# A change to a kernel

A Trainium2 kernel in Tile for eight cores. Each change is traced through the code before it is run; then its result is given, and at the end why.

## The inputs

From the reference program:

~~~python
kernel_name = 'mk_seq_preln_d1_jaxref_r4_40e712'
~~~

The reference program's inputs, by name, type and shape, before any split over the cores:

~~~text
L0_attn_x: bfloat16 [8, 512, 256]
L0_attn_ln1_w: bfloat16 [256]
L0_attn_ln1_b: bfloat16 [256]
L0_attn_q_w: bfloat16 [64, 256]
L0_attn_q_b: bfloat16 [64]
L0_attn_k_w: bfloat16 [64, 256]
L0_attn_k_b: bfloat16 [64]
L0_attn_v_w: bfloat16 [256, 256]
L0_attn_v_b: bfloat16 [256]
L0_attn_o_w: bfloat16 [256, 256]
L0_attn_o_b: bfloat16 [256]
L0_attn_ln2_w: bfloat16 [256]
L0_attn_ln2_b: bfloat16 [256]
L0_attn_f1_w: bfloat16 [1024, 256]
L0_attn_f1_b: bfloat16 [1024]
L0_attn_f2_w: bfloat16 [256, 1024]
L0_attn_f2_b: bfloat16 [256]
L0_ffn_W_fc: bfloat16 [1024, 256]
L0_ffn_ln_w: bfloat16 [1024]
L0_ffn_ln_b: bfloat16 [1024]
L0_ffn_W_proj: bfloat16 [256, 1024]
~~~

## The kernel

This version passes the check below.

~~~python
from contextlib import ExitStack
import concourse.bass as bass
import concourse.tile as tile
from concourse import mybir
from concourse.libnrt import get_dma_mask_from_physical, logical_to_physical_core_id
FP = mybir.dt.float32
BF = mybir.dt.bfloat16
ACT = mybir.ActivationFunctionType
ALU = mybir.AluOpType
AX = mybir.AxisListType
PSUM = bass.MemoryType.PSUM
GROUP = [list(range(8))]
EPS = 1e-5
CORES = ("core_a", "core_b", "hbm")
def input_shard_spec():
    return {
        "L0_attn_x": (CORES, None, None),
        "L0_attn_f1_w": (CORES, None),
        "L0_attn_f1_b": (CORES,),
        "L0_attn_f2_w": (None, CORES),
        "L0_ffn_W_fc": (CORES, None),
        "L0_ffn_W_proj": (None, CORES),
        "L0_ffn_ln_w": (CORES,),
        "L0_ffn_ln_b": (CORES,),
    }
def kernel(tc, ins, outs):
    nc = tc.nc
    with (
        tc.tile_pool(name="const", bufs=1) as cp,
        tc.tile_pool(name="work", bufs=2) as wp,
        tc.tile_pool(name="ptr", bufs=2, space=PSUM) as ptr,
        tc.tile_pool(name="pmm", bufs=4, space=PSUM) as pmm,
        tc.tile_pool(name="psm", bufs=2, space=PSUM) as psm,
    ):
        body(tc, nc, ins, outs, cp, wp, ptr, pmm, psm)
class InOrder:
    def __init__(self, tc, eng):
        self.tc, self.eng, self.last = tc, eng, None
    def pin(self, ins):
        if self.last is not None:
            self.tc.add_manual_dep(
                ins.ins, self.last.ins.name,
                mybir.DependencyInfo(mybir.DependencyClass.NoSync, mybir.DependencyReason.DATA),
                reason="keep_in_program_order",
            )
        self.last = ins
        return ins
    def __getattr__(self, name):
        f = getattr(self.eng, name)
        def call(*a, **k):
            return self.pin(f(*a, **k))
        return call
def body(tc, nc, ins, outs, cp, wp, ptr, pmm, psm):
    out = outs[0]
    x = ins["L0_attn_x"]
    g = lambda n: ins["L0_attn_" + n]
    V, S, G, T, Y = (InOrder(tc, e) for e in (nc.vector, nc.scalar, nc.gpsimd, nc.tensor, nc.sync))
    plan = []
    st8 = {}
    def at(t, fn, *a):
        plan.append((t, len(plan), fn, a))
    ident = cp.tile([128, 128], BF, name="ident")
    G.memset(ident[:], 1.0)
    G.affine_select(out=ident[:], in_=ident[:], compare_op=ALU.is_equal, fill=0.0, base=0,
                    pattern=[[1, 128]], channel_multiplier=-1)
    nhalf = cp.tile([128, 4], FP, name="nhalf")
    V.memset(nhalf[:], -0.5)
    ones = cp.tile([128, 128], BF, name="ones")
    V.memset(ones[:], 1.0)
    onesf = cp.tile([128, 128], FP, name="onesf")
    V.memset(onesf[:], 1.0)
    vt = cp.tile([128, 4, 257], BF, name="vt")
    V.memset(vt[:, :, 256:257], 1.0)
    m2f = cp.tile([128, 261], FP, name="m2f")
    V.memset(m2f[:].bitcast(BF)[:, 512:514], 1.0)
    xs = cp.tile([128, 4, 256], BF, name="xs")
    xsrc = x[0, :, :].rearrange("(c p) d -> p c d", p=128)
    ow = cp.tile([128, 2, 256], BF, name="ow")
    vw = cp.tile([128, 2, 256], BF, name="vw")
    qk = cp.tile([128, 256], BF, name="qk")
    f1n = cp.tile([128, 256], BF, name="f1n")
    f2n = cp.tile([128, 2, 128], BF, name="f2n")
    fpn = cp.tile([128, 2, 256], BF, name="fpn")
    obr = cp.tile([128, 256], BF, name="obr")
    f2br = cp.tile([128, 256], BF, name="f2br")
    va = cp.tile([128, 5], BF, name="va")
    vo = cp.tile([128, 2], BF, name="vo")
    vb = cp.tile([128, 5], BF, name="vb")
    vc = cp.tile([128, 2], BF, name="vc")
    def col(t, i, v, n, eng):
        eng.dma_start(t[:, i:i + n], v[:].rearrange("(k p) -> p k", k=n))
    with nc.allow_non_contiguous_dma(reason="vector columns"):
        Y.dma_start(xs[:, 0, :], xsrc[:, 0, :])
        Y.dma_start(qk[0:64, :], g("q_w")[:, :])
        Y.dma_start(qk[64:128, :], g("k_w")[:, :])
        Y.dma_start(ow[:], g("o_w")[:, :].rearrange("(k p) d -> p k d", p=128))
        Y.dma_start(vw[:], g("v_w")[:, :].rearrange("(k p) d -> p k d", p=128))
        Y.dma_start(xs[:, 1, :], xsrc[:, 1, :])
        Y.dma_start(f1n[:], g("f1_w")[:, :])
        Y.dma_start(f2n[:], g("f2_w")[:, :].rearrange("(k p) h -> p k h", p=128))
        col(vb, 0, g("ln2_w"), 2, Y)
        col(vb, 2, g("ln2_b"), 2, Y)
        col(vb, 4, g("f1_b"), 1, Y)
        Y.dma_start(xs[:, 2:4, :], xsrc[:, 2:4, :])
        Y.dma_start(fpn[:, 0, :], ins["L0_ffn_W_fc"][:, :])
        Y.dma_start(fpn[:, 1, :].rearrange("p (k h) -> p k h", k=2),
                    ins["L0_ffn_W_proj"][:, :].rearrange("(k p) h -> p k h", p=128))
        Y.dma_start(obr[:], g("o_b")[:].unsqueeze(0).to_broadcast([128, 256]))
        col(vc, 0, ins["L0_ffn_ln_w"], 1, Y)
        col(vc, 1, ins["L0_ffn_ln_b"], 1, Y)
        Y.dma_start(f2br[:], g("f2_b")[:].unsqueeze(0).to_broadcast([128, 256]))
        col(va, 0, g("ln1_w"), 2, G)
        col(va, 2, g("ln1_b"), 2, G)
        G.dma_start(va[0:64, 4:5], g("q_b")[:].unsqueeze(1))
        G.dma_start(va[64:128, 4:5], g("k_b")[:].unsqueeze(1))
    mask = cp.tile([128, 128], BF, name="mask")
    identf = cp.tile([128, 128], FP, name="identf")
    def mk_mask():
        G.affine_select(out=mask[:], in_=ones[:], compare_op=ALU.is_ge, fill=0.0, base=0,
                        pattern=[[1, 128]], channel_multiplier=-1)
    gs = cp.tile([128, 2], FP, name="gs")
    gr = cp.tile([128, 8, 2], FP, name="gr")
    m1f = cp.tile([128, 257], FP, name="m1f")
    w12f = cp.tile([128, 8, 257], FP, name="w12f")
    w34f = cp.tile([128, 8, 261], FP, name="w34f")
    m1, w12, m2, w34 = (t[:].bitcast(BF) for t in (m1f, w12f, m2f, w34f))
    o = [cp.tile([128, 256], BF, name=f"o{c}") for c in range(4)]
    every = [cp.tile([128, 8, 256], BF, name=f"every{c}") for c in range(4)]
    vaf = cp.tile([128, 6], FP, name="vaf")
    vbf = cp.tile([128, 5], FP, name="vbf")
    vcf = cp.tile([128, 2], FP, name="vcf")
    qkT = cp.tile([128, 2, 128], BF, name="qkT")
    woT = cp.tile([128, 2, 256], BF, name="woT")
    wvo = cp.tile([128, 2, 256], BF, name="wvo")
    vbo = cp.tile([1, 256], BF, name="vbo")
    def four(shape, dt, nm, n=4):
        return [cp.tile(shape, dt, name=f"{nm}{c}") for c in range(n)]
    xn = four([128, 256], BF, "xn")
    y0 = four([128, 256], BF, "y0")
    xf = four([128, 256], BF, "xf")
    y1 = four([128, 256], FP, "y1")
    res = four([128, 256], FP, "res")
    hn = four([128, 256], BF, "hn")
    x1 = four([128, 256], FP, "x1")
    x1l = four([128, 256], FP, "x1l")
    zn = four([128, 256], BF, "zn")
    xnT = four([128, 2, 128], BF, "xnT")
    hnT = four([128, 2, 256], BF, "hnT", 2)
    znT = four([128, 2, 256], BF, "znT", 2)
    phq = four([64, 128], BF, "phq")
    phk = four([64, 128], BF, "phk")
    g1 = four([128, 8, 256], BF, "g1", 2)
    g2 = four([128, 8, 256], BF, "g2", 2)
    g2s = four([128, 8, 256], BF, "g2s", 2)
    mv0 = four([128, 2], FP, "mv0")
    mv1 = four([128, 2], FP, "mv1")
    mv2 = four([128, 2], FP, "mv2")
    tt = four([128, 4], FP, "tt")
    rs = four([128, 5], FP, "rs")
    csr = cp.tile([128, 256], FP, name="csr")
    lbr = cp.tile([128, 256], FP, name="lbr")
    with ExitStack() as stack:
        def enter():
            st8["cc"] = stack.enter_context(tc.collective(
                replica_groups=GROUP, sems=7,
                shared_outs=[gr[:], w12f[:], w34f[:]] + [e[:] for e in every]))
            for one in st8["cc"].barrier_signals:
                if one.engine == mybir.EngineType.Pool:
                    tc.add_manual_dep(one, G.last.ins.name,
                                      mybir.DependencyInfo(mybir.DependencyClass.NoSync, mybir.DependencyReason.DATA),
                                      reason="keep_in_program_order")
        def bcast(i, dst, src):
            cc = st8["cc"]
            inc = cc.remote_dma_broadcast_einops(dst, src, remote_sem=cc.sems[i], repeat="R p f -> S p R f")
            G.pin(cc.last_trigger)
            cc.wait_inc(cc.sems[i], inc, acquire=[dst])
        def power(c, i):
            G.tensor_tensor(rs[c][:, i:i + 1], tt[c][:, i:i + 1], nhalf[:, 0:1], ALU.pow)
        def bn(src, nm, c):
            st = st8["bn", nm, c] = wp.tile([128, 6], FP, name="bn" + nm, bufs=4)
            V.bn_stats(st[:], src)
        def ag(mv, nm, c, i, m_=1.0, a_=EPS):
            V.bn_aggr(mv[:], st8["bn", nm, c][:])
            V.tensor_scalar(tt[c][:, i:i + 1], mv[:, 1:2], m_, a_, ALU.mult, ALU.add)
        def va_cast():
            V.tensor_copy(vaf[:, 0:5], va[:])
            V.tensor_scalar(vaf[:, 5:6], va[:, 4:5], 1.0, None, ALU.add)
        def vb_cast():
            V.tensor_copy(vbf[:], vb[:])
        def vc_cast():
            V.tensor_copy(vcf[:], vc[:])
        def vo_load():
            with nc.allow_non_contiguous_dma(reason="vector columns"):
                col(vo, 0, g("v_b"), 2, G)
        def tr2(src):
            p = ptr.tile([128, 2, 128], BF, name="p", tag="tr")
            for k in range(2):
                T.transpose(p[:, k, :], src(k), ident[:])
            return p
        def wo_t(k):
            st8["wo", k] = tr2(lambda m: ow[:, m, k * 128:(k + 1) * 128])
        def wo_e(k):
            S.copy(woT[:, k, :].rearrange("p (m f) -> p m f", m=2), st8["wo", k][:])
        def qk_t():
            st8["qk"] = tr2(lambda k: qk[:, k * 128:(k + 1) * 128])
        def qk_e():
            S.copy(qkT[:], st8["qk"][:])
        def wvo_m():
            for d in range(2):
                p = st8["wvo", d] = pmm.tile([128, 256], FP, name="pw", tag="mm")
                for k in range(2):
                    T.matmul(p[:], vw[:, k, d * 128:(d + 1) * 128], woT[:, k, :], start=k == 0, stop=k == 1)
        def wvo_e():
            S.copy(wvo[:, 0, :], st8["wvo", 0][:])
            V.tensor_copy(wvo[:, 1, :], st8["wvo", 1][:])
        def vbo_m():
            pb = st8["vbo"] = psm.tile([1, 256], FP, name="pb", tag="sm")
            for k in range(2):
                T.matmul(pb[:], vo[:, k:k + 1], woT[:, k, :], start=k == 0, stop=k == 1)
        def vbo_e():
            S.copy(vbo[:], st8["vbo"][:])
        def bn0(c):
            bn(xs[:, c, :], "a", c)
        def ag0(c):
            ag(mv0[c], "a", c, 0, 1.0 + EPS, EPS * EPS)
        def ag0b(c):
            V.tensor_scalar(tt[c][:, 1:2], mv0[c][:, 1:2], EPS, None, ALU.add)
        def xn_(c):
            V.tensor_scalar(xn[c][:], xs[:, c, :], mv0[c][:, 0:1], rs[c][:, 0:1], ALU.subtract, ALU.mult)
        def nm_(c):
            V.tensor_scalar(rs[c][:, 4:5], mv0[c][:, 0:1], rs[c][:, 1:2], -1.0, ALU.mult, ALU.mult)
        def y0_(c):
            S.activation(y0[c][:], xs[:, c, :], ACT.Identity, bias=rs[c][:, 4:5], scale=rs[c][:, 1:2])
        def y0_add(c):
            G.tensor_tensor(y0[c][:], y0[c][:], obr[:], ALU.add)
        def xf_add(c):
            G.tensor_tensor(xf[c][:], xs[:, c, :], f2br[:], ALU.add)
        def xn_t(c):
            st8["xn", c] = tr2(lambda k: xn[c][:, k * 128:(k + 1) * 128])
        def xn_e(c):
            p = st8["xn", c]
            V.tensor_scalar(xnT[c][:, 0, :], p[:, 0, :], vaf[:, 0:1], vaf[:, 2:3], ALU.mult, ALU.add)
            S.activation(xnT[c][:, 1, :], p[:, 1, :], ACT.Identity, bias=vaf[:, 3:4], scale=vaf[:, 1:2])
        def qk_m(c):
            pq = st8["pq", c] = pmm.tile([128, 128], FP, name="pq", tag="mm")
            for k in range(2):
                T.matmul(pq[:], qkT[:, k, :], xnT[c][:, k, :], start=k == 0, stop=k == 1)
        def exp_(c):
            pq = st8["pq", c]
            e = st8["e", c] = wp.tile([128, 128], BF, name="e", bufs=4)
            S.activation(e[:], pq[:], ACT.Exp, bias=vaf[:, 4:5])
            z = st8["z", c] = wp.tile([128, 128], BF, name="z", bufs=4)
            S.activation(z[:], pq[:], ACT.Identity, bias=vaf[:, 5:6])
        def phi_(c):
            e, z = st8["e", c], st8["z", c]
            V.scalar_tensor_tensor(phq[c][:], e[0:64, :], 1.0, z[0:64, :], ALU.min, ALU.max)
            V.scalar_tensor_tensor(phk[c][:], e[64:128, :], 1.0, z[64:128, :], ALU.min, ALU.max)
        def v_m(c):
            p = st8["pv", c] = pmm.tile([128, 256], FP, name="pv", tag="mm")
            for k in range(2):
                T.matmul(p[:], xnT[c][:, k, :], wvo[:, k, :], start=k == 0, stop=False)
            T.matmul(p[:], ones[0:1, 0:128], vbo[:], start=False, stop=True)
        def v_e(c):
            S.copy(vt[:, c, 0:256], st8["pv", c][:])
        def sc_m(c):
            ps = st8["ps", c] = pmm.tile([128, 4, 128], FP, name="ps", tag="mm")
            for j in range(c, -1, -1):
                T.matmul(ps[:, j, :], phk[j][:], phq[c][:], start=True, stop=True)
        def sc_e(c):
            ps = st8["ps", c]
            sc = st8["sc", c] = wp.tile([128, 4, 128], BF, name="sc", bufs=4)
            V.tensor_tensor(sc[:, c, :], ps[:, c, :], mask[:], ALU.mult)
            if c:
                S.copy(sc[:, 0:c, :], ps[:, 0:c, :])
        def av_m(c):
            sc = st8["sc", c]
            pa = st8["pa", c] = pmm.tile([128, 257], FP, name="pa", tag="mm")
            for j in range(c + 1):
                T.matmul(pa[:], sc[:, j, :], vt[:, j, :], start=j == 0, stop=j == c)
        def den_(c):
            pa = st8["pa", c]
            d = st8["den", c] = wp.tile([128, 2], FP, name="den", bufs=4)
            V.tensor_scalar(d[:, 0:1], pa[:, 256:257], 1e-6, None, ALU.add)
            V.reciprocal(d[:, 1:2], d[:, 0:1])
        def y1_(c):
            V.scalar_tensor_tensor(y1[c][:], st8["pa", c][:, 0:256], st8["den", c][:, 1:2], y0[c][:], ALU.mult, ALU.add)
        def bn1(c):
            bn(y1[c][:], "b", c)
        def ag1(c):
            ag(mv1[c], "b", c, 2)
        def res_(c):
            G.tensor_tensor(res[c][:], xf[c][:], y1[c][:], ALU.add)
        def hn_(c):
            V.tensor_scalar(hn[c][:], y1[c][:], mv1[c][:, 0:1], rs[c][:, 2:3], ALU.subtract, ALU.mult)
        def hn_t(c):
            st8["hn", c] = tr2(lambda k: hn[c][:, k * 128:(k + 1) * 128])
        def hn_e(c):
            S.copy(hnT[c // 2][:, :, (c % 2) * 128:(c % 2 + 1) * 128], st8["hn", c][:])
        def f1_t():
            st8["f1"] = tr2(lambda k: f1n[:, k * 128:(k + 1) * 128])
        def f1_e():
            u = st8["f1u"] = wp.tile([128, 2, 128], BF, name="f1u")
            S.copy(u[:], st8["f1"][:])
        def f1_s():
            for k in range(2):
                V.tensor_scalar(m1[:, k * 128:(k + 1) * 128], st8["f1u"][:, k, :], vbf[:, k:k + 1], None, ALU.mult)
        def f1_b():
            pb = st8["f1b"] = psm.tile([128, 1], FP, name="pb", tag="sm")
            for k in range(2):
                T.matmul(pb[:], st8["f1u"][:, k, :], vb[:, 2 + k:3 + k], start=k == 0, stop=k == 1)
        def f1_bv():
            V.tensor_tensor(m1f[:, 256:257], st8["f1b"][:], vbf[:, 4:5], ALU.add)
        def f2_t():
            st8["f2"] = tr2(lambda m: f2n[:, m, :])
        def f2_e():
            S.copy(m1[:, 256:512].rearrange("p (m f) -> p m f", m=2), st8["f2"][:])
        def gamma_sum():
            for i in range(2):
                j = wp.tile([128, 256], BF, name="junk")
                S.activation(j[:], fpn[:, i, :], ACT.Abs, accum_out=gs[:, i:i + 1])
        def q_g():
            gt = st8["gt"] = wp.tile([128, 2], FP, name="gt")
            V.tensor_reduce(gt[:], gr[:].rearrange("p r a -> p a r"), axis=AX.X, op=ALU.add)
        def q_gm():
            gt = st8["gt"]
            pg = st8["pg"] = psm.tile([128, 2], FP, name="pg", tag="sm")
            T.matmul(pg[:], onesf[:], gt[:], start=True, stop=True)
        def q_q():
            pg = st8["pg"]
            th = wp.tile([128, 2, 2], FP, name="th")
            n = 0.5 / (1024 * 256)
            V.tensor_scalar(th[:, 0, :], pg[:], n, 0.5e-6, ALU.mult, ALU.add)
            V.tensor_scalar(th[:, 1, :], pg[:], -n, -0.5e-6, ALU.mult, ALU.add)
            a = wp.tile([128, 2, 256], BF, name="a")
            q = st8["q"] = wp.tile([128, 2, 256], BF, name="q")
            for i in range(2):
                V.tensor_scalar(a[:, i, :], fpn[:, i, :], th[:, 1, i:i + 1], None, ALU.is_lt)
                V.scalar_tensor_tensor(q[:, i, :], fpn[:, i, :], th[:, 0, i:i + 1], a[:, i, :], ALU.is_gt, ALU.subtract)
        def q_t():
            q = st8["q"]
            st8["q0"] = tr2(lambda k: q[:, 0, k * 128:(k + 1) * 128])
            st8["q1"] = tr2(lambda k: q[:, 1, k * 128:(k + 1) * 128])
        def q_e():
            S.copy(m2[:, 0:256].rearrange("p (m f) -> p m f", m=2), st8["q0"][:])
            pu = st8["pu"] = wp.tile([128, 2, 128], BF, name="pu")
            V.tensor_copy(pu[:], st8["q1"][:])
            V.tensor_scalar(m2[:, 256:512].rearrange("p (m f) -> p m f", m=2), pu[:], vcf[:, 0:1], None, ALU.mult)
        def q_c():
            pc = st8["pc"] = psm.tile([128, 2, 2], FP, name="pc", tag="sm")
            for m in range(2):
                T.matmul(pc[:, m, :], st8["pu"][:, m, :], vc[:], start=True, stop=True)
        def q_cv():
            V.tensor_copy(m2f[:, 257:261], st8["pc"][:].rearrange("p a b -> p (a b)"))
        def identf_():
            V.tensor_copy(identf[:], ident[:])
        def rows_v():
            ct = st8["ct"] = wp.tile([128, 4], FP, name="ct")
            V.tensor_reduce(ct[:], w34f[:, :, 257:261].rearrange("p r a -> p a r"), axis=AX.X, op=ALU.add)
        def rows_m():
            ct = st8["ct"]
            pr = st8["pr"] = psm.tile([128, 2, 2, 128], FP, name="pr", tag="sm")
            for t in range(2):
                for m in range(2):
                    T.matmul(pr[:, t, m, :], ct[:, 2 * m + t:2 * m + t + 1].to_broadcast([128, 128]), identf[:],
                             start=True, stop=True)
        def rows_e():
            S.copy(csr[:], st8["pr"][:, 0, :, :].rearrange("p a b -> p (a b)"))
            S.copy(lbr[:], st8["pr"][:, 1, :, :].rearrange("p a b -> p (a b)"))
        def f1_up(h, b):
            p = st8["pf", h, b] = pmm.tile([128, 256], FP, name="pf", tag="mm")
            for k in range(2):
                T.matmul(p[:], w12[:, b, k * 128:(k + 1) * 128], hnT[h][:, k, :], start=k == 0, stop=k == 1)
        def g1_(h, b):
            S.activation(g1[h][:, b, :], st8["pf", h, b][:], ACT.Gelu, bias=w12f[:, b, 256:257])
        def f1_down(c, b):
            h, cs = c // 2, slice((c % 2) * 128, (c % 2 + 1) * 128)
            if b == 0:
                st8["pd", c] = pmm.tile([128, 256], FP, name="pf2", tag="mm")
            T.matmul(st8["pd", c][:], g1[h][:, b, cs], w12[:, b, 256:512], start=b == 0, stop=b == 7)
        def x1_(c):
            V.tensor_tensor(x1[c][:], st8["pd", c][:], res[c][:], ALU.add)
        def bn2(c):
            bn(x1[c][:], "c", c)
        def ag2(c):
            ag(mv2[c], "c", c, 3)
        def zn_(c):
            V.tensor_scalar(zn[c][:], x1[c][:], mv2[c][:, 0:1], rs[c][:, 3:4], ALU.subtract, ALU.mult)
        def zn_t(c):
            st8["zn", c] = tr2(lambda k: zn[c][:, k * 128:(k + 1) * 128])
        def zn_e(c):
            V.tensor_copy(znT[c // 2][:, :, (c % 2) * 128:(c % 2 + 1) * 128], st8["zn", c][:])
        def lb_add(c):
            G.tensor_tensor(x1l[c][:], x1[c][:], lbr[:], ALU.add)
        def f2_up(h, b):
            p = st8["pg2", h, b] = pmm.tile([128, 2, 256], FP, name="pg2", tag="mm")
            for bb in range(2):
                for k in range(2):
                    T.matmul(p[:, bb, :], w34[:, b + bb, k * 128:(k + 1) * 128], znT[h][:, k, :], start=k == 0, stop=k == 1)
        def g2_(h, b):
            S.activation(g2[h][:, b:b + 2, :], st8["pg2", h, b][:], ACT.Gelu)
        def sq(h, b):
            V.tensor_tensor(g2s[h][:, b:b + 2, :], g2[h][:, b:b + 2, :], g2[h][:, b:b + 2, :], ALU.mult)
        def sums(c, b):
            h, cs = c // 2, slice((c % 2) * 128, (c % 2 + 1) * 128)
            if b == 0:
                st8["psq", c] = psm.tile([128, 1], FP, name="psq", tag="sm")
            T.matmul(st8["psq", c][:], g2s[h][:, b, cs], ones[:, 0:1], start=b == 0, stop=b == 7)
        def f2_down(c, b):
            h, cs = c // 2, slice((c % 2) * 128, (c % 2 + 1) * 128)
            if b == 0:
                st8["pp", c] = pmm.tile([128, 257], FP, name="pp", tag="mm")
            T.matmul(st8["pp", c][:], g2[h][:, b, cs], w34[:, b, 256:513], start=b == 0, stop=b == 7)
        def var_(c):
            psq = st8["psq", c]
            q2 = st8["q2", c] = wp.tile([128, 4], FP, name="q2", bufs=4)
            V.tensor_scalar(q2[:, 3:4], st8["pp", c][:, 256:257], -1.0 / 1024, None, ALU.mult)
            V.tensor_tensor(q2[:, 0:1], q2[:, 3:4], q2[:, 3:4], ALU.mult)
            V.scalar_tensor_tensor(q2[:, 1:2], psq[:], 1.0 / 1024, q2[:, 0:1], ALU.mult, ALU.subtract)
            V.tensor_scalar(q2[:, 2:3], q2[:, 1:2], 0.0, EPS, ALU.max, ALU.add)
        def vp_(c):
            q2 = st8["q2", c]
            rr = st8["rr", c] = wp.tile([128, 2], FP, name="rr", bufs=4)
            if c < 2:
                G.tensor_tensor(rr[:, 0:1], q2[:, 2:3], nhalf[:, 0:1], ALU.pow)
            else:
                S.activation(rr[:, 1:2], q2[:, 2:3], ACT.Ln)
                S.activation(rr[:, 0:1], rr[:, 1:2], ACT.Exp, scale=-0.5)
        def o_(c):
            t = wp.tile([128, 256], FP, name="t")
            V.scalar_tensor_tensor(t[:], csr[:], st8["q2", c][:, 3:4], st8["pp", c][:, 0:256], ALU.mult, ALU.add)
            V.scalar_tensor_tensor(o[c][:], t[:], st8["rr", c][:, 0:1], x1l[c][:], ALU.mult, ALU.add)
        def ln_load():
            S.preload_act_table_set("natural_log_exp_and_others")
        def gelu_load():
            S.preload_act_table_set("gelu_and_others")
        def tail():
            cc = st8["cc"]
            for arm in tc.SwitchCoreId([mybir.EngineType.Pool, mybir.EngineType.SP], n=128):
                rank = arm.logical % 8
                if rank:
                    to = logical_to_physical_core_id(arm.logical - rank)
                    mask_ = get_dma_mask_from_physical(int(arm), to)
                    for c in range(4):
                        cc.remote_dma(every[c][:, rank, :], o[c][:], remote_sem=cc.sems[3 + c], pid=to % 8,
                                      routing_id=arm.pa.rid, dma_engine_mask=mask_)
                else:
                    inc = 0
                    for r in range(1, 8):
                        frm = logical_to_physical_core_id(arm.logical + r)
                        inc += get_dma_mask_from_physical(frm, int(arm)).bit_count()
                    for c in range(4):
                        rows_ = slice(c * 128, (c + 1) * 128)
                        cc.wait_inc(cc.sems[3 + c], inc, acquire=[every[c][:]])
                        nc.sync.dma_start(out[0, rows_, :], o[c][:])
                        nc.sync.dma_start(out[1:8, rows_, :].rearrange("r p d -> p r d"), every[c][:, 1:8, :])
        at(3.6, wo_t, 0)
        at(3.65, wo_t, 1)
        at(3.9, wo_e, 0)
        at(3.9, wo_e, 1)
        at(3.95, wvo_m)
        at(3.0, va_cast)
        at(3.3, qk_t)
        at(3.6, qk_e)
        at(4.0, vbo_m)
        at(4.25, wvo_e)
        at(4.3, vbo_e)
        at(2.9, mk_mask)
        at(6.9, vc_cast)
        at(2.85, vo_load)
        LAG = 1.2
        for c in range(4):
            u = LAG * c
            at(2.2 + u, bn0, c)
            at(2.5 + u, ag0, c)
            at(2.8 + u, ag0b, c)
            at(2.8 + u, power, c, 0)
            at(3.4 + u, power, c, 1)
            at(3.4 + u, xn_, c)
            at(3.8 + u, xn_t, c)
            at(4.2 + u, xn_e, c)
            at(4.6 + u, qk_m, c)
            at(4.8 + u, v_m, c)
            at(4.95 + u, exp_, c)
            at(5.3 + u, v_e, c)
            at(5.35 + u, phi_, c)
            at(5.38 + u, nm_, c)
            at(5.4 + u, y0_, c)
            at(5.7 + u, y0_add, c)
            at(5.75 + u, sc_m, c)
            at(6.0 + u, sc_e, c)
            at(6.4 + u, av_m, c)
            at(6.8 + u, den_, c)
            at(7.0 + u, y1_, c)
            at(7.4 + u, bn1, c)
            at(7.7 + u, ag1, c)
            at(7.5 + u, xf_add, c)
            at(8.0 + u, power, c, 2)
            at(8.1 + u, res_, c)
            at(8.6 + u, hn_, c)
            at(9.0 + u, hn_t, c)
            at(9.3 + u, hn_e, c)
        at(5.6, f1_t)
        at(5.65, f2_t)
        at(5.9, f1_e)
        at(6.1, f2_e)
        at(6.2, vb_cast)
        at(6.3, f1_s)
        at(6.4, f1_b)
        at(6.45, f1_bv)
        at(6.7, bcast, 1, w12f[:], m1f[:])
        at(6.9, gamma_sum)
        at(7.8, bcast, 0, gr[:], gs[:])
        at(12.0, q_g)
        at(12.2, q_gm)
        at(12.4, q_q)
        at(13.6, q_t)
        at(13.9, q_e)
        at(14.3, q_c)
        at(14.4, q_cv)
        at(14.8, bcast, 2, w34f[:], m2f[:])
        for b in range(8):
            for h in range(2):
                at(11.0 + 0.35 * b + 3 * h, f1_up, h, b)
                at(11.3 + 0.35 * b + 3 * h, g1_, h, b)
        for c in range(4):
            u = (c % 2) * 1.1 + (c // 2) * 2.6
            for b in range(8):
                at(16.8 + u + 0.01 * b, f1_down, c, b)
            at(17.9 + u, x1_, c)
            at(18.2 + u, bn2, c)
            at(18.5 + u, ag2, c)
            at(18.7 + u, power, c, 3)
            at(19.3 + u, zn_, c)
            at(19.8 + u, zn_t, c)
            at(20.1 + u, zn_e, c)
        at(15.0, identf_)
        at(19.8, rows_v)
        at(19.85, rows_m)
        at(20.2, rows_e)
        for c in range(4):
            at(21.0 + c, lb_add, c)
        for h in range(2):
            for b in range(0, 8, 2):
                at(21.5 + 0.3 * b + 2.6 * h, f2_up, h, b)
                at(21.8 + 0.3 * b + 2.6 * h, g2_, h, b)
                at(22.0 + 0.3 * b + 2.6 * h, sq, h, b)
        for c in range(4):
            u = 1.5 * c
            for b in range(8):
                at(26.9 + u + 0.01 * b, sums, c, b)
                at(27.0 + u + 0.01 * b, f2_down, c, b)
            at(28.0 + u, var_, c)
            at(28.1 + u, vp_, c)
            at(28.2 + u, o_, c)
        at(30.5, ln_load)
        at(10.0, gelu_load)
        at(99.0, tail)
        at(4.0, enter)
        for _, _, fn, a in sorted(plan, key=lambda e: e[:2]):
            fn(*a)
~~~

## The check

Each version is built for the chip and then run in the instruction-level simulator with its race detector on. The run must end, and the outputs must be finite and agree with the reference within bounds. A version can fail by a data race, a semaphore race, a deadlock, NaN or inf, wrong values, a read of memory that it has not written, or a refusal by the build. The simulator fills memory that was never written with NaN and refuses most reads of bytes that still belong to an earlier tile. Tile gives a tile its slot at its first write; tiles of one tag take their slots in the order in which the code first writes them, while other ready work may be reordered; a deadlock over slots is found when the kernel is built. The race detector takes semaphore waits and drains, with what follows from them, as order. Queue order serves between TensorE's matmuls and transposes, except in the row-tile case below; on another engine it does not order a compute instruction's write after an earlier compute instruction's read, whatever the distance. It also counts as data races, when nothing orders them, two engines on one PSUM bank and 32-partition quadrant, reads included; two matmuls from different row tiles of one tiling mode into one bank and quadrant; and two Pool instructions in which different Q7 cores both read or both write the same 16 partitions, the cores being counted from each operand's start partition. A wait on an engine's compute instruction covers its earlier compute instructions. Most reads of SBUF or PSUM bytes last written under another tensor's name are refused, padding included.

## Change 1, to the kernel above

~~~diff
--- before.py
+++ after.py
@@ -11,6 +11,7 @@
 PSUM = bass.MemoryType.PSUM
 GROUP = [list(range(8))]
 EPS = 1e-5
+EA = 1e-6
 CORES = ("core_a", "core_b", "hbm")
 def input_shard_spec():
     return {
@@ -59,6 +60,10 @@
     st8 = {}
     def at(t, fn, *a):
         plan.append((t, len(plan), fn, a))
+    obr = cp.tile([2, 257], BF, name="obr")
+    obf = cp.tile([2, 257], FP, name="obf")
+    epl = cp.tile([2, 257], BF, name="epl")
+    pick = cp.tile([2, 2], FP, name="pick")
     ident = cp.tile([128, 128], BF, name="ident")
     G.memset(ident[:], 1.0)
     G.affine_select(out=ident[:], in_=ident[:], compare_op=ALU.is_equal, fill=0.0, base=0,
@@ -73,6 +78,10 @@
     V.memset(vt[:, :, 256:257], 1.0)
     m2f = cp.tile([128, 261], FP, name="m2f")
     V.memset(m2f[:].bitcast(BF)[:, 512:514], 1.0)
+    V.memset(pick[:], 0.0)
+    V.memset(pick[0:1, 1:2], 1.0)
+    V.tensor_scalar(pick[:, 0:1], pick[:, 1:2], -1.0, 1.0, ALU.mult, ALU.add)
+    V.memset(obr[:, 256:257], 1.0)
     xs = cp.tile([128, 4, 256], BF, name="xs")
     xsrc = x[0, :, :].rearrange("(c p) d -> p c d", p=128)
     ow = cp.tile([128, 2, 256], BF, name="ow")
@@ -81,7 +90,6 @@
     f1n = cp.tile([128, 256], BF, name="f1n")
     f2n = cp.tile([128, 2, 128], BF, name="f2n")
     fpn = cp.tile([128, 2, 256], BF, name="fpn")
-    obr = cp.tile([128, 256], BF, name="obr")
     f2br = cp.tile([128, 256], BF, name="f2br")
     va = cp.tile([128, 5], BF, name="va")
     vo = cp.tile([128, 2], BF, name="vo")
@@ -101,11 +109,11 @@
         col(vb, 0, g("ln2_w"), 2, Y)
         col(vb, 2, g("ln2_b"), 2, Y)
         col(vb, 4, g("f1_b"), 1, Y)
+        Y.dma_start(obr[:, 0:256], g("o_b")[:].unsqueeze(0).to_broadcast([2, 256]))
         Y.dma_start(xs[:, 2:4, :], xsrc[:, 2:4, :])
         Y.dma_start(fpn[:, 0, :], ins["L0_ffn_W_fc"][:, :])
         Y.dma_start(fpn[:, 1, :].rearrange("p (k h) -> p k h", k=2),
                     ins["L0_ffn_W_proj"][:, :].rearrange("(k p) h -> p k h", p=128))
-        Y.dma_start(obr[:], g("o_b")[:].unsqueeze(0).to_broadcast([128, 256]))
         col(vc, 0, ins["L0_ffn_ln_w"], 1, Y)
         col(vc, 1, ins["L0_ffn_ln_b"], 1, Y)
         Y.dma_start(f2br[:], g("f2_b")[:].unsqueeze(0).to_broadcast([128, 256]))
@@ -218,21 +226,25 @@
             for k in range(2):
                 T.matmul(pb[:], vo[:, k:k + 1], woT[:, k, :], start=k == 0, stop=k == 1)
         def vbo_e():
-            S.copy(vbo[:], st8["vbo"][:])
+            V.tensor_tensor(vbo[:], st8["vbo"][:], obr[0:1, 0:256], ALU.add)
+        def eps_():
+            V.tensor_scalar(obf[:], obr[:], EA, None, ALU.mult)
+            V.tensor_copy(epl[:], obf[:])
+            V.tensor_tensor(obf[:], obf[:], epl[:], ALU.subtract)
+            V.tensor_scalar(obf[:], obf[:], pick[:, 0:1], None, ALU.mult)
+            V.scalar_tensor_tensor(epl[:], epl[:], pick[:, 1:2], obf[:], ALU.mult, ALU.add)
         def bn0(c):
             bn(xs[:, c, :], "a", c)
         def ag0(c):
             ag(mv0[c], "a", c, 0, 1.0 + EPS, EPS * EPS)
         def ag0b(c):
             V.tensor_scalar(tt[c][:, 1:2], mv0[c][:, 1:2], EPS, None, ALU.add)
+        def rho_(c):
+            V.scalar_tensor_tensor(rs[c][:, 4:5], rs[c][:, 1:2], tt[c][:, 0:1], rs[c][:, 0:1], ALU.mult, ALU.mult)
         def xn_(c):
             V.tensor_scalar(xn[c][:], xs[:, c, :], mv0[c][:, 0:1], rs[c][:, 0:1], ALU.subtract, ALU.mult)
-        def nm_(c):
-            V.tensor_scalar(rs[c][:, 4:5], mv0[c][:, 0:1], rs[c][:, 1:2], -1.0, ALU.mult, ALU.mult)
         def y0_(c):
-            S.activation(y0[c][:], xs[:, c, :], ACT.Identity, bias=rs[c][:, 4:5], scale=rs[c][:, 1:2])
-        def y0_add(c):
-            G.tensor_tensor(y0[c][:], y0[c][:], obr[:], ALU.add)
+            G.tensor_tensor(y0[c][:], xn[c][:], rs[c][:, 4:5].to_broadcast([128, 256]), ALU.mult)
         def xf_add(c):
             G.tensor_tensor(xf[c][:], xs[:, c, :], f2br[:], ALU.add)
         def xn_t(c):
@@ -276,12 +288,12 @@
             sc = st8["sc", c]
             pa = st8["pa", c] = pmm.tile([128, 257], FP, name="pa", tag="mm")
             for j in range(c + 1):
-                T.matmul(pa[:], sc[:, j, :], vt[:, j, :], start=j == 0, stop=j == c)
+                T.matmul(pa[:], sc[:, j, :], vt[:, j, :], start=j == 0, stop=False)
+            T.matmul(pa[:], ones[0:2, 0:128], epl[:], start=False, stop=True)
         def den_(c):
             pa = st8["pa", c]
             d = st8["den", c] = wp.tile([128, 2], FP, name="den", bufs=4)
-            V.tensor_scalar(d[:, 0:1], pa[:, 256:257], 1e-6, None, ALU.add)
-            V.reciprocal(d[:, 1:2], d[:, 0:1])
+            V.reciprocal(d[:, 1:2], pa[:, 256:257])
         def y1_(c):
             V.scalar_tensor_tensor(y1[c][:], st8["pa", c][:, 0:256], st8["den", c][:, 1:2], y0[c][:], ALU.mult, ALU.add)
         def bn1(c):
@@ -448,11 +460,13 @@
                     for r in range(1, 8):
                         frm = logical_to_physical_core_id(arm.logical + r)
                         inc += get_dma_mask_from_physical(frm, int(arm)).bit_count()
+                    rows4 = [slice(c * 128, (c + 1) * 128) for c in range(4)]
                     for c in range(4):
-                        rows_ = slice(c * 128, (c + 1) * 128)
+                        Y.dma_start(out[0, rows4[c], :], o[c][:])
+                    for c in range(4):
+                        rows_ = rows4[c]
                         cc.wait_inc(cc.sems[3 + c], inc, acquire=[every[c][:]])
-                        nc.sync.dma_start(out[0, rows_, :], o[c][:])
-                        nc.sync.dma_start(out[1:8, rows_, :].rearrange("r p d -> p r d"), every[c][:, 1:8, :])
+                        Y.dma_start(out[1:8, rows_, :].rearrange("r p d -> p r d"), every[c][:, 1:8, :])
         at(3.6, wo_t, 0)
         at(3.65, wo_t, 1)
         at(3.9, wo_e, 0)
@@ -466,6 +480,7 @@
         at(4.3, vbo_e)
         at(2.9, mk_mask)
         at(6.9, vc_cast)
+        at(4.25, eps_)
         at(2.85, vo_load)
         LAG = 1.2
         for c in range(4):
@@ -483,9 +498,8 @@
             at(4.95 + u, exp_, c)
             at(5.3 + u, v_e, c)
             at(5.35 + u, phi_, c)
-            at(5.38 + u, nm_, c)
+            at(5.35 + u, rho_, c)
             at(5.4 + u, y0_, c)
-            at(5.7 + u, y0_add, c)
             at(5.75 + u, sc_m, c)
             at(6.0 + u, sc_e, c)
             at(6.4 + u, av_m, c)
~~~

### Trace

1. The hunks in order.
 - New constant `EA = 1e-6`.
 - New const tiles: `obr` [2,257] BF, `obf` [2,257] FP, `epl` [2,257] BF and `pick` [2,2] FP. The old `obr` [128,256] goes.
 - Four VectorE writes build `pick` and column 256 of `obr`.
 - The `o_b` load moves ahead of `xs[:, 2:4]` and fills `obr[:, 0:256]` on two partitions.
 - `vbo_e` moves from ScalarE to VectorE and adds `o_b`. `eps_` builds `epl`.
 - `rho_` replaces `nm_` in `rs[c][:, 4:5]`. `y0_` moves to GpSimd. `y0_add` goes.
 - `av_m` gains a last matmul with K=2 into `pa`, tag "mm". `den_` drops its addition.
 - `tail` issues the four `out[0]` stores before the waits, through `Y`.
 - The plan gains `eps_` at 4.25 and `rho_` at 5.35+u, and loses `nm_` and `y0_add`.

2. `pick`. `V.memset(pick[:], 0.0)` fills all four words, then `pick[0:1, 1:2]` becomes 1. Column 1 is (1, 0). `V.tensor_scalar(pick[:, 0:1], pick[:, 1:2], -1.0, 1.0, ...)` gives column 0 = (0, 1). The Trainium skill warns that a same-engine read after write on VectorE needs a semaphore. These are tile accesses, so Tile generates the wait. Every word read has been written.

3. `obr` bytes. Does any read meet an unwritten byte? A row has 257 elements, 514 bytes. The DMA writes bytes 0 to 511 of both partitions and the memset writes bytes 512 to 513. `eps_` reads all 257 columns, and `vbo_e` reads row 0, columns 0 to 255. Both writers come earlier in the traced program, so each read depends on the writers of the bytes it reads. The source is a broadcast, which a DMA source may be.

4. `eps_` by hand, for a column with bias b.
 - `obf` = 1e-6·b in fp32, and `epl` = its bf16 rounding, h.
 - `obf - epl` = l, the remainder, on both rows.
 - `obf` times `pick[:, 0:1]` gives (0, l).
 - `epl*pick[:, 1:2] + obf` gives (h, 0) + (0, l) = (h, l).
 - Column 256 does the same with b = 1, so h + l is 1e-6 to about 16 bits.
 - In-place operands have the same addresses and shapes, so nothing is offset. All operands start at partition 0, so no quadrants differ.

5. The matmul `T.matmul(pa[:], ones[0:2, 0:128], epl[:], start=False, stop=True)`. Stationary is [2,128], moving is [2,257], both bf16, output [128,257] fp32 = 1028 bytes, inside a 2048-byte bank.
 - Trip c=0: j=0 has start and no stop, then `epl` adds.
 - Trip c=2: j=0 starts, j=1 and j=2 add, then `epl` adds.
 - Trip c=3: four score matmuls and then `epl`.
 - `first_mm` appears once per group, and the final write accumulates on set bits in all 257 columns. `ones` and `epl` both start at partition 0, and the score operands do as well, so the row positions never start at different row tiles.

6. Does the algebra hold? `vbo` now carries v_b·Wo + o_b, and `v_m` adds it to every row of `vt`. Then `pa[:, 0:256]` = N + D·o_b + EA·o_b, where D is the sum of scores, and `pa[:, 256]` = D + EA. The quotient is N/(D+EA) + o_b. The old path gave N/(D+1e-6) plus `obr` in `y0`. The values agree apart from bf16 rounding of v plus o_b, which is the size of the earlier rounding of `y0`. Closed by `V.reciprocal(d[:, 1:2], pa[:, 256:257])`, whose input holds the epsilon. `d[:, 0:1]` is now unwritten, but `y1_` reads only column 1.

7. `rho_`: (rs1 · tt0) · rs0. rs0 is tt0^-0.5, so tt0·rs0 = 1/rs0 and rho = rs1/rs0. `xn` = (x − mean)·rs0, so `xn`·rho = (x − mean)·rs1, the old `y0` without bias. `tt` column 0 is written only by `ag0`; columns 2 and 3 belong to later steps. `power(c, 1)` at 3.4+u precedes 5.35+u.

8. `y0_` on GpSimd reads bf16 `xn` and an fp32 column broadcast with step 0, all in SBUF, and writes bf16. `res_` already mixes bf16 and fp32 inputs in the same kind of instruction, so GpSimd's mixed dtypes are in use. Pool order: `y0_(2)` at 7.8 was planned before the `bcast` at 7.8, so it issues first. It waits on `rho_(2)` at 7.75 on VectorE, and nothing earlier there needs a later Pool instruction. The same partitions go to the same Q7 cores, as every operand starts at partition 0.

9. `vbo_e` on VectorE: one PSUM input, one SBUF input, bf16 SBUF output. That stays within the one-PSUM-input limit the skill gives. It runs at 4.3, after `eps_` at 4.25 and after `vbo_m` at 4.0, and frees the "sm" slot before `f1_b` at 6.4. Tags and first-write order of "mm", "sm" and "tr" are unchanged, and `vbo_e` frees its slot early enough, so a new slot cycle is unlikely.

10. Waits removed with blocks: ScalarE's `y0_` ordered reads of `rs` and `xs`, and `y0_add` read `obr`. No remaining line depends on them; `y1_` now waits on GpSimd's `y0_` through the tile `y0[c]`.

11. The tail. `Y.dma_start(out[0, rows4[c], :], o[c][:])` reads `o[c]`, written by `o_`, which Tile tracks. It needs nothing from other cores, so issuing it before `cc.wait_inc` breaks no order. The `out[1:8]` store follows its own wait, whose `acquire` names `every[c]`. Could rank 0 hold the senders up? Senders run `remote_dma` from their own arms and wait on nothing from these stores.

12. The pin inside the arms. `Y.last` at the first rank-0 arm is the `f2br` load; in a second such arm it would be a store of an earlier arm. The edge is NoSync, points backward in trace order, and adds no semaphore wait. How the builder treats an edge between two arms is not in the printed lines. Such arms also touch the same `every[c]` and `out` rows, so a backward relation between arms is not new in kind.

13. Weighing. No fault follows from the printed lines. The riskiest new access is the K=2 accumulation of `epl` into `pa`, closed by `start=j == 0` on the first matmul only and by the (h, l) rows of `eps_`. The remaining doubt is the pinned store across arms. The forecast is that the version passes.

Verdict before the run: it passes the check (chance of passing: 85 in 100).

### Result

The version deadlocked.

~~~text
concourse.bass_interp.DeadlockException: Deadlock detected!
Core 0, ins I-905, BassTileSwitchBlock from kernel.py::450 deadlocked waiting for instruction I-1045, InstDMACopy from kernel.py::52 to start in instruction I-905
Core 0, ins I-905, BassTileSwitchBlock from kernel.py::450 deadlocked waiting for instruction I-1141, InstDMACopy from kernel.py::52 to start in instruction I-905
Core 0, ins I-905, BassTileSwitchBlock from kernel.py::450 deadlocked waiting for in
~~~

## Trying a fix

On core 0 the switch I-905 waits for I-1045 and I-1141, DMA copies issued by `return self.pin(f(*a, **k))`, to start inside it; the third entry is cut. In `tail` only the two `Y.dma_start` calls come through that line. `pin` ties each to `Y.last`, and `Y.last` survives from one arm to the next, so the first store of a later rank-0 arm names the last store of an earlier one. A core executes one arm, so that predecessor may never start there. I-1045 and I-1141 are likely such stores. Step 12 saw the edge but let it pass. Both calls must leave the chain: mending one leaves an edge through the other. Plain `nc.sync.dma_start` does so and keeps the early `out[0]` stores. The sends carry no pin.

~~~diff
--- before.py
+++ after.py
@@ -463,9 +463,9 @@
                     rows4 = [slice(c * 128, (c + 1) * 128) for c in range(4)]
                     for c in range(4):
-                        Y.dma_start(out[0, rows4[c], :], o[c][:])
+                        nc.sync.dma_start(out[0, rows4[c], :], o[c][:])
                     for c in range(4):
                         rows_ = rows4[c]
                         cc.wait_inc(cc.sems[3 + c], inc, acquire=[every[c][:]])
-                        Y.dma_start(out[1:8, rows_, :].rearrange("r p d -> p r d"), every[c][:, 1:8, :])
+                        nc.sync.dma_start(out[1:8, rows_, :].rearrange("r p d -> p r d"), every[c][:, 1:8, :])
         at(3.6, wo_t, 0)
         at(3.65, wo_t, 1)
~~~

No manual edge then joins two arms, as in the passing kernel. Tile still makes each `out[0]` store wait for `o_`, and each `out[1:8]` store for its announced count. Without pins the stores in an arm may be reordered, but they write disjoint rows of `out`. The remaining risk is a fault hidden behind the deadlock, in the K=2 matmul on `epl` or in `y0_` on GpSimd; steps 3 to 8 speak against one. Chance of passing: 88 in 100.

The patched version passed the check.

The pass confirms that the pinned stores were the fault; it does not test either line alone, and the patched version was not run on a chip. The patch also removes the pins between stores of one arm and the pin from the first store to the `f2br` load, so that the edges between arms decide is read from the code and not isolated by the run. The patch cures the fault for the check, keeps the early `out[0]` stores and gives up only the program-order pins on the stores. One sentence in the try does not explain the deadlock: "A core executes one arm, so that predecessor may never start there". The build stopped before any core executed an arm.

## Why change 1 failed

The rule is that a manual edge must not join two arms of one switch, because the block is ordered as one unit and then waits for an instruction that it holds itself. The message's "to start in instruction" shows the block waiting for its own contents, `pin` shows the edge between arms, and the pass shows that the pins were at fault. The fault arises while the instructions are ordered, whichever arm a core would take. Before the change, plain `nc.sync.dma_start` kept both stores out of `pin`.

On a chip. The build stops while the instructions are being ordered, so no program exists and nothing reaches a chip.

The trace in hindsight. Step 12 reached the place and let it go. It worked out that `Y.last` "in a second such arm it would be a store of an earlier arm", then closed on two assumptions. The first was that a NoSync edge which "adds no semaphore wait" is harmless; such an edge still constrains the order in which instructions are placed. The second was that shared accesses to `every[c]` and `out` make a backward relation between arms "not new in kind". Those accesses are declared through Tile, whereas `add_manual_dep` names one particular instruction inside another arm.

The printed code held the evidence for the edge, though not for how the builder treats it: `pin` sets `self.last = ins` and nothing resets it between arms, and the version before the change wrote `nc.sync.dma_start` for both stores while using `Y` for the loads.

Step 11 asked only about semaphores and data, and left the changed wrapper to step 12. Step 13 then ranked the K=2 accumulation as the riskiest access and kept the pinned store only as a remaining doubt. The patched version keeps the lines of steps 2 to 9 and passes. One order in step 8 is wrong, without harm: `5.4 + u` for c=2 comes out in floating point just above 7.8, so the `bcast` at 7.8 is issued before `y0_(2)`, not after it.

To carry over. When a change routes instructions inside `SwitchCoreId` arms through a wrapper that adds manual dependencies on the last instruction it saw, follow that remembered instruction from arm to arm: an edge between two arms can make the switch block wait on its own contents, even if it is NoSync.
